# A change to a kernel

A Trainium2 kernel in raw Bass. Each change is traced through the code before it is run; then its result is given, and at the end why.

## The inputs

From the reference program:

~~~python
kernel_name = 'mk_xattn_seq_d2_seqx_r4_ddf4c1'
~~~

The reference program's inputs, by name, type and shape:

~~~text
x: float32 [4, 512, 256]
ctx_768: float32 [4, 1601, 192]
L0_xattn_Wq1: float32 [256, 1024]
L0_xattn_Wk1: float32 [256, 1024]
L0_xattn_Wv1: float32 [256, 1024]
L0_xattn_Wo1: float32 [1024, 256]
L0_xattn_bo1: float32 [256]
L0_xattn_Wq2: float32 [256, 1024]
L0_xattn_Wk2: float32 [192, 1024]
L0_xattn_Wv2: float32 [192, 1024]
L0_xattn_Wo2: float32 [1024, 256]
L0_xattn_bo2: float32 [256]
L0_xattn_Wp: float32 [256, 2048]
L0_xattn_bp: float32 [2048]
L0_xattn_Wf: float32 [1024, 256]
L0_xattn_bf: float32 [256]
L0_xattn_g1: float32 [256]
L0_xattn_b1: float32 [256]
L0_xattn_g2: float32 [256]
L0_xattn_b2: float32 [256]
L0_xattn_g3: float32 [256]
L0_xattn_b3: float32 [256]
L1_xattn_sq_w: float32 [256, 256]
L1_xattn_sk_w: float32 [256, 256]
L1_xattn_sv_w: float32 [256, 256]
L1_xattn_so_w: float32 [256, 256]
L1_xattn_so_b: float32 [256]
L1_xattn_cq_w: float32 [256, 256]
L1_xattn_ck_w: float32 [192, 256]
L1_xattn_cv_w: float32 [192, 256]
L1_xattn_co_w: float32 [256, 256]
L1_xattn_co_b: float32 [256]
L1_xattn_n1_g: float32 [256]
L1_xattn_n1_b: float32 [256]
L1_xattn_n2_g: float32 [256]
L1_xattn_n2_b: float32 [256]
L1_xattn_n3_g: float32 [256]
L1_xattn_n3_b: float32 [256]
L1_xattn_n4_g: float32 [256]
L1_xattn_n4_b: float32 [256]
L1_xattn_f1_w1: float32 [256, 1024]
L1_xattn_f1_b1: float32 [1024]
L1_xattn_f1_w2: float32 [1024, 256]
L1_xattn_f1_b2: float32 [256]
L1_xattn_f2_w1: float32 [256, 1024]
L1_xattn_f2_b1: float32 [1024]
L1_xattn_f2_w2: float32 [1024, 256]
L1_xattn_f2_b2: float32 [256]
~~~

## The kernel

This version passes the check below. Parts that the changes do not touch are left out, as marked.

~~~python
from contextlib import ExitStack
import concourse.bass as bass
from concourse import mybir
F32 = mybir.dt.float32
F32R = mybir.dt.float32r
ALU = mybir.AluOpType
ACT = mybir.ActivationFunctionType
AX = mybir.AxisListType
P = 128
B = 4
NQ = 512
DIM = 256
KT = DIM // P
CTX = 192
CROWS = 2 * P
CREST = CTX - P
SC = 1601
SCP = SC + 1
HEADS = 16
FF = 1024
FT = FF // P
EPS = 1e-5
BANK = 512
class Attention:
    def __init__(self, name, layer, keys, cross):
        self.name, self.layer, self.keys, self.cross = name, layer, keys, cross
        self.dh = 64 if layer == 0 else 16
# ... lines 28 to 31 left out
        self.NG = B * self.groups_b
        self.kp = keys + keys % 2
        self.NC = -(-keys // P)
        self.NCP = -(-self.NC // 2)
        self.U = self.NCP * self.G
        self.scale = self.dh ** -0.5
        self.NB = -(-keys // BANK)
        self.blk = keys if self.NB == 1 else 402
        self.block_at = [0] if self.NB == 1 else [0, 400, 800, keys - 402]
        self.rows = self.inner // self.groups_b
    def chunk_rows(self, c):
        return min(P, self.keys - c * P)
    def pair(self, cp):
        return [c for c in (2 * cp, 2 * cp + 1) if c < self.NC]
SELF0 = Attention("self0", 0, NQ, False)
CROSS0 = Attention("cross0", 0, SC, True)
SELF1 = Attention("self1", 1, NQ, False)
CROSS1 = Attention("cross1", 1, SC, True)
VECTORS = [("L0_xattn_bo1", 2), ("L0_xattn_bo2", 2), ("L0_xattn_bp", 16), ("L0_xattn_bf", 2),
           ("L0_xattn_g1", 2), ("L0_xattn_b1", 2), ("L0_xattn_g2", 2), ("L0_xattn_b2", 2),
           ("L0_xattn_g3", 2), ("L0_xattn_b3", 2), ("L1_xattn_so_b", 2), ("L1_xattn_co_b", 2),
           ("L1_xattn_n1_g", 2), ("L1_xattn_n1_b", 2), ("L1_xattn_n2_g", 2), ("L1_xattn_n2_b", 2),
           ("L1_xattn_n3_g", 2), ("L1_xattn_n3_b", 2), ("L1_xattn_n4_g", 2), ("L1_xattn_n4_b", 2),
           ("L1_xattn_f1_b1", 8), ("L1_xattn_f1_b2", 2), ("L1_xattn_f2_b1", 8), ("L1_xattn_f2_b2", 2)]
VEC_AT, _n = {}, 0
for _name, _w in VECTORS:
    VEC_AT[_name] = _n
    _n += _w
NVEC = _n
def words(ap):
    return ap.bitcast(F32) if ap.dtype == F32R else ap
class Program:
    def __init__(self, nc, ins, out, keep):
        self.nc, self.ins, self.out, self.keep = nc, ins, out, keep
        self.phase_sems, self.old_sems, self.handles, self.old_handles = ExitStack(), ExitStack(), [], []
        def dram(name, shape, dt):
            return nc.dram_tensor(name, shape, dt, kind="Internal").ap()
        self.x = dram("x_scratch", [B, P, KT, NQ], F32)
        self.q, self.k, self.v, self.o = {}, {}, {}, {}
        for a in (SELF0, CROSS0, SELF1, CROSS1):
            self.q[a.name] = [dram(f"q_{p}_{a.name}", [a.NG, a.rows, NQ], F32) for p in ("hi", "lo")]
            self.k[a.name] = [dram(f"k_{p}_{a.name}", [a.NG, a.rows, a.kp], F32) for p in ("hi", "lo")]
            self.v[a.name] = dram(f"v_{a.name}", [a.NG, P, a.NC, P], F32)
            self.o[a.name] = [dram(f"o_{p}_{a.name}", [a.NG, P, NQ], F32) for p in ("hi", "lo")]
        self.vec = self.sbuf("vectors", [P, NVEC], F32)
        self.ones = self.sbuf("ones", [P, P], F32)
        self.mean_ones = self.sbuf("mean_ones", [P, P], F32)
        self.ident = self.sbuf("ident", [P, P], F32)
        self.den_pick = self.sbuf("den_pick", [P, 4], F32)
    def sbuf(self, name, shape, dt):
        return self.keep.enter_context(self.nc.sbuf_tensor(name, shape, dt))
    def sem(self, name):
        handle = self.phase_sems.enter_context(self.nc.semaphore(name))
        self.handles.append(handle)
        return handle
    def start_phase(self):
        self.old_sems.close()
        self.old_sems, self.old_handles = self.phase_sems, self.handles
        self.phase_sems, self.handles = ExitStack(), []
    def clear_old(self, pool):
        for handle in self.old_handles:
            pool.sem_clear(handle)
    def vcol(self, name, t):
        at = VEC_AT[name] + t
        return self.vec[:, at:at + 1]
def setup_phase(pr):
    nc = pr.nc
    pr.start_phase()
    vec_loaded, const_step = pr.sem("vec_loaded"), pr.sem("const_step")
    with ExitStack() as st:
        block = st.enter_context(nc.Block())
        @block.sync
        def _(sp):
            sp.dma_start(pr.vec[:], pr.ins["vec"]).then_inc(vec_loaded, 16)
            sp.wait_ge(vec_loaded, 16)
        @block.gpsimd
        def _(pool):
            nc.gpsimd.memset(pr.ones[:], 1.0)
            nc.gpsimd.memset(pr.mean_ones[:], 1.0 / DIM)
            nc.gpsimd.memset(pr.ident[:], 0.0).then_inc(const_step, 1)
            nc.gpsimd.memset(pr.den_pick[:], 0.0).then_inc(const_step, 1)
            pool.wait_ge(const_step, 2)
            nc.gpsimd.affine_select(out=pr.ident[:], in_=pr.ident[:], compare_op=ALU.not_equal, fill=1.0,
                                    base=0, pattern=[[-1, P]], channel_multiplier=1).then_inc(const_step, 1)
            nc.gpsimd.affine_select(out=pr.den_pick[:], in_=pr.den_pick[:], compare_op=ALU.not_equal, fill=1.0,
                                    base=-16, pattern=[[-32, 4]], channel_multiplier=1).then_inc(const_step, 1)
            pool.wait_ge(const_step, 4)
def project_phase(pr, name, after=None, ff=None, attn=None, x_in=None, x_out=None):
    nc = pr.nc
# ... lines 121 to 124 left out
    cross = a is not None and a.cross
# ... lines 126 to 129 left out
    NV = a.NC if attn else 0
    AHEAD = {("mean", 0), ("var", 0), ("scale", 0), ("shift", 0), ("after", 0), ("after", 1), ("residual", 0)}
# ... lines 132 to 135 left out
    vs = [("v", ch) for ch in range(NV)]
# ... lines 137 to 159 left out
    def d_tiles(kind):
        return {"mean": 1, "var": 1, "q": 1, "k": 1, "out": 1, "gate": int(geglu)}.get(kind, 0)
    def a_tiles(kind):
        return {"gate": 1, "v": vhalf}.get(kind, 0)
    PRE = 2
    ND, NA = sum(d_tiles(k) for k, _ in order), sum(a_tiles(k) for k, _ in order)
    GR = 2 if geglu else 3
    NAB = 2 if after else 4
    NSPLIT = qt * (1 + len(kcols))
    SPL = 4
    VPL = 4 if cross and ff else 2
# ... lines 171 to 173 left out
    def ln_no(ln, b):
        return b * n_ln + ln
    def last_ln():
        return n_ln - 1
    def sem(what):
        return pr.sem(f"{name}_{what}")
    w_raw = [sem(f"w_raw{s}") for s in range(5 + bool(ff) + geglu)]
# ... lines 181 to 185 left out
    HALVES = [slice(0, NQ // 2), slice(NQ // 2, NQ)]
    centred = sem("centred")
    squared, inverted, rooted, scaled = sem("squared"), sem("inverted"), sem("rooted"), sem("scaled")
# ... lines 189 to 193 left out
    with ExitStack() as st:
        def sb(what, shape, dt=F32):
            return st.enter_context(nc.sbuf_tensor(f"{name}_{what}", shape, dt))
        weights = []
        def weight(which, p, t, n):
            pair = [sb(f"{which}_{h}", [p, t, n], F32R) for h in ("hi", "lo")]
            weights.append((which, pair[0], pair[1], p, t, n))
            return pair
# ... lines 202 to 230 left out
        ps = st.enter_context(nc.psum_tensor(f"{name}_ps", [P, 8, BANK], F32))
# ... lines 232 to 250 left out
        NR = len(rooms)
        def raw_piece(i):
            p, t, n = pieces[i][3:6]
            return rooms[i % NR][0:p, 0:t * n].rearrange("p (t n) -> p t n", t=t)
        block = st.enter_context(nc.Block())
        def product3(out, w, wsl, y, ysl, kts):
            n = 0
            for kt in range(kts):
                for wi, yi in ((0, 0), (0, 1), (1, 0)):
                    last = nc.tensor.matmul(out, w[wi][(slice(None), kt) + wsl], y[yi][(slice(None), kt) + ysl],
                                            start=(n == 0), stop=(n == 3 * kts - 1))
                    n += 1
            return last
        def product5(out, x_, xsl, y, ysl):
            pairs = [(x_[0][:, 0], y[0][:, 0]), (x_[0][:, 0], y[1][:, 0]), (x_[1][:, 0], y[0][:, 0]),
                     (x_[0][:, 1], y[0][:, 1])]
            rest = (x_[0], y[1]) if x_ is not c else (x_[1], y[0])
            pairs.append(tuple(t[:, 1] for t in rest))
            for n, (p_, r_) in enumerate(pairs):
                last = nc.tensor.matmul(out, p_[:, xsl], r_[:, ysl], start=(n == 0), stop=(n == 4))
            return last
        def d_count(b, d):
            return PRE + b * ND + d if b is not None else d
        def k_place(m):
            c0, w = kcols[m % len(kcols)]
            return m // len(kcols), c0, w
        @block.sync
        def _(sp):
            def load_x(b):
                sp.dma_start(x_from[:], x_in[bass.ds(b, 1)].rearrange("b p t n -> (b p) t n")).then_inc(x_loaded, 16)
            def load_o(b):
                for h in range(2):
                    sp.dma_start(words(o[h][:]), pr.o[after[0].name][h][bass.ds(b * ko, ko)]
                                 .rearrange("g p n -> p g n")).then_inc(o_loaded, 16)
            def load_context(b):
                sp.dma_start(ctx_raw[:], pr.ins["ctx"][bass.ds(b, 1)].rearrange("b p t s -> (b p) t s"))\
                    .then_inc(ctx_loaded, 16)
            def rows_of(scr, b, m, c0, w):
                flat = scr.rearrange("(b g) r s -> b (g r) s", b=B)
                return flat[bass.ds(b, 1), m * P:(m + 1) * P, c0:c0 + w].rearrange("b r s -> (b r) s")
            def store_split(b, step, d, scr, m, c0, w):
                n = split_no[step]
                sp.wait_ge(d_read, 1 + d_count(b, d) + 1)
                for part, src in zip(scr, (sp_hi, sp_lo)):
                    sp.dma_start(rows_of(part, b, m, c0, w), words(src[:, n % SPL, 0:w]))\
                        .then_inc(split_stored[n % SPL], 16)
# ... lines 297 to 357 left out
        def _(pool):
            pr.clear_old(pool)
            if attn and a.layer == 1:
                pad = v_sb[:].rearrange("p s (h m) -> p (s h) m", m=32)
                nc.gpsimd.memset(pad[:, :, 16:32], 0.0).then_inc(pad_done, 1)
                pool.wait_ge(pad_done, 1)
                nc.gpsimd.memset(pad[:, :, 16:17], 1.0).then_inc(pad_done, 1)
# ... lines 365 to 369 left out
                def d_bank():
                    if b is not None:
                        pe.wait_ge(d_read, 1 + d_count(b, max(d - 3, 0)))
                    return ps[:, d % 4, :]
                def a_bank():
                    pe.wait_ge(a_read, 1 + b * NA + max(ac - NAB + 1, 0))
                    return ps[:, 4 + ac % NAB, :]
                def statistic(src):
                    out = d_bank()
                    for kt in range(KT):
                        last = nc.tensor.matmul(out, pr.mean_ones[:], src[:, kt, :],
                                                start=(kt == 0), stop=(kt == KT - 1))
                    last.then_inc(d_tile, 1)
# ... lines 383 to 458 left out
                def u_round(m):
                    if geglu:
                        act.wait_ge(d_read, 1 + d_count(b, m + 1))
                    else:
                        act.wait_ge(a_read, 1 + b * NA + m + 1)
                    nc.scalar.copy(u[0][:, m, :], uf[:, m % GR, :]).then_inc(u_hi, 1)
# ... lines 465 to 534 left out
                def tile_here():
                    dve.wait_ge(d_tile, d_count(b, d) + 1)
                    return ps[:, d % 4, :]
                def u_low(m):
                    dve.wait_ge(u_hi, b * FT + m + 1)
                    nc.vector.tensor_tensor(u[1][:, m, :], uf[:, m % GR, :], u[0][:, m, :].bitcast(F32),
                                            ALU.subtract).then_inc(u_lo, 1)
# ... lines 542 to 627 left out
def attend_phase(pr, name, a):
    nc = pr.nc
    pr.start_phase()
    G, M, NC, NCP, U, NG, KP, NB, S = a.G, a.M, a.NC, a.NCP, a.U, a.NG, a.kp, a.NB, a.keys
    wide = a.layer == 0
    SLOTS = 3 if a.cross else 4
    RC = SLOTS
    IH = 4 * NB
    NI = IH * G
    NLOAD = 4 if wide else 8
    NLOAD2 = (3 if wide else 1) + (NC * P > S)
    PIECE = P
    E = NC * G
    MXB, SCB = (3, 3) if a.cross else (4, 2)
    assert SLOTS * NI % MXB == 0 and SLOTS * E % SCB == 0
    def chunk_step(cp, h, k):
        return 2 * G * cp + len(a.pair(cp)) * h + k
    def items_until(u):
        return min(NI, -(-(u + 1) * NI // (U - 1)))
    row_at = [min(U - 1, next(u for u in range(U) if items_until(u) >= (h + 1) * IH) + 1) for h in range(G)]
    row_at[G - 1] = U
    def value_at(j):
        return j // 2 * G + G + 1 + j % 2 * (G // 2)
    RAW_AT = value_at(NC - 1) + 1
    MERGE_AT = U + 1
    DEN_AT = U + 3 if wide else RAW_AT + 2
    DEN_COPY_AT = SPREAD_AT = INVERT_AT = DEN_AT + 1
    if wide and NCP > 2:
        RECIP_AT = [DEN_AT + 2 + k for k in range(4)]
        DIVIDE_AT = RECIP_AT[3] + 1
    elif wide:
        RECIP_AT, DIVIDE_AT = [DEN_AT + 2, DEN_AT + 4, DEN_AT + 4, DEN_AT + 5], DEN_AT + 5
    else:
        DIVIDE_AT = DEN_AT + 2
    HIGH_AT = DIVIDE_AT + 1
    LOW_AT = HIGH_AT + 1
    PEEL = max(2, LOW_AT // U)
    assert LOW_AT < (PEEL + 1) * U
    DEN_BACK, DEN_U = DEN_AT // U, DEN_AT % U
# ... lines 667 to 670 left out
    def sem(what):
        return pr.sem(f"{name}_{what}")
    loaded = [sem(f"loaded{r}") for r in range(SLOTS)]
    loaded2 = [sem(f"loaded_second{r}") for r in range(SLOTS)]
    zeros_set, first_zeros, ones_set = sem("zeros_set"), sem("first_zeros"), sem("ones_set")
    item_done, item_read, max_done = sem("item_done"), sem("item_read"), sem("max_done")
    row_done, row_copied = sem("row_done"), sem("row_copied")
    st_done, exp_done, pv_done, pv_copied = sem("st_done"), sem("exp_done"), sem("pv_done"), sem("pv_copied")
    pool_sum, dve_sum, merged = sem("pool_sum"), sem("dve_sum"), sem("merged")
    den_done, den_copied, inverted, divided = sem("den_done"), sem("den_copied"), sem("inverted"), sem("divided")
    spread = sem("spread")
    aux_read = den_copied if wide else divided
    o_hi_done, o_lo_done = sem("o_hi_done"), sem("o_lo_done")
    o_stored = [sem(f"o_stored{s}") for s in range(SLOTS)]
    with ExitStack() as st:
        def sb(what, shape, dt=F32):
            return st.enter_context(nc.sbuf_tensor(f"{name}_{what}", shape, dt))
        MR = 64 if wide else 96
        ROWS = 65 if wide else P
        kst = [sb(f"k_stack{r}", [P, G, KP], F32R) for r in range(SLOTS)]
        qst = [sb(f"q_stack{r}", [P, G, NQ], F32R) for r in range(SLOTS)]
# ... lines 692 to 694 left out
        prob = sb("prob", [P, RC, G, 2, BANK])
        blk_max = sb("blk_max", [P, SLOTS, G, 4, NB])
        row_max = sb("row_max", [P, SLOTS, G, 4, 1]) if NB > 1 else blk_max
# ... lines 698 to 701 left out
            den = sb("den", [P, SLOTS, NQ])
        else:
            inv_cols = sb("inv_cols", [P, SLOTS, 4 * G])
        o_full = sb("o_full", [P, SLOTS, NQ])
        o_hi, o_lo = sb("o_hi", [P, SLOTS, NQ], F32R), sb("o_lo", [P, SLOTS, NQ], F32R)
        mx = st.enter_context(nc.psum_tensor(f"{name}_mx", [P, MXB, BANK], F32))
        sc = st.enter_context(nc.psum_tensor(f"{name}_sc", [P, SCB, BANK], F32))
        pv = st.enter_context(nc.psum_tensor(f"{name}_pv", [P, BANK], F32))
        aux = st.enter_context(nc.psum_tensor(f"{name}_aux", [P, BANK], F32))
        block = st.enter_context(nc.Block())
        def prob_of(c, cp, h):
            return prob[:, (c * NCP + cp) % RC, h]
        def groups(eng, body, end):
            for i in range(PEEL):
                body(i // SLOTS, i % SLOTS, i)
            rounds = (NG - PEEL - end) // SLOTS
            with eng.Fori(0, rounds, 1) as q:
                for c in range(PEEL, PEEL + SLOTS):
                    body(q, c, None)
            for i in range(PEEL + SLOTS * rounds, NG):
                body(i // SLOTS, i % SLOTS, i)
        def late(u, at):
            return at // U if at % U == u else 0
        def exists(n, back):
            return n is None or n >= back
        def drain(steps):
            todo = [(g * U + at, g, step) for at, step in steps for g in range(NG - PEEL, NG)
                    if g * U + at >= NG * U]
            for _, g, step in sorted(todo, key=lambda x: x[0]):
                step(g // SLOTS, g % SLOTS)
        @block.sync
        def _(sp):
            def load(q, c):
                r, one = c % SLOTS, bass.ds(SLOTS * q + c, 1)
                k_hi, k_lo = (t[one].rearrange("g (h r) s -> r (g h) s", h=G) for t in pr.k[a.name])
                q_hi, q_lo = (t[one].rearrange("g (h r) s -> r (g h) s", h=G) for t in pr.q[a.name])
                if wide:
                    moves = [(kst[r][0:64], k_hi), (kst[r][64:128], k_lo), (qst[r][0:64], q_hi),
                             (qst[r][64:128], q_hi), (k2[r][0:64], k_hi), (q2[r][0:64], q_lo)]
                else:
                    moves = [(kst[r][16 * n:16 * n + 16], (k_hi, k_lo)[n % 2]) for n in range(4)]
                    moves += [(qst[r][16 * n:16 * n + 16], (q_hi, q_lo)[n // 2]) for n in range(4)]
                vs = pr.v[a.name][one].rearrange("g p c m -> (g p) c m")
                full = S // P
                moves.append((v[r][:, 0:full, :], vs[:, 0:full, :]))
                if full < NC:
                    rows = a.chunk_rows(full)
                    moves.append((v[r][0:rows, full:NC, :], vs[0:rows, full:NC, :]))
                assert len(moves) == NLOAD + NLOAD2
                for m, (dst, src) in enumerate(moves):
                    sp.dma_start(words(dst), src).then_inc(loaded[r] if m < NLOAD else loaded2[r], 16)
            def store(q, c):
                r, i = c % SLOTS, SLOTS * q + c
                sp.wait_ge(o_lo_done, i + 1)
                for dst, src in zip(pr.o[a.name], (o_hi, o_lo)):
                    sp.dma_start(dst[bass.ds(i, 1)].rearrange("i p n -> (i p) n"), words(src[:, r, :]))\
                        .then_inc(o_stored[r], 16)
            def main(q, c, n):
                if n != 0:
                    sp.wait_ge(pv_done, (SLOTS * q + c) * NC)
                if n is None or n + SLOTS - 1 < NG:
                    load(q, c + SLOTS - 1)
                if exists(n, LOW_AT // U):
                    store(q, c - LOW_AT // U)
            for stored in o_stored:
                sp.sem_inc(stored, 1)
            for g in range(SLOTS - 1):
                load(0, g)
            groups(sp, main, SLOTS - 1)
            for g in range(NG - LOW_AT // U, NG):
                store(g // SLOTS, g % SLOTS)
            for r in range(SLOTS):
                sp.wait_ge(o_stored[r], 1 + 32 * len(range(r, NG, SLOTS)))
        @block.gpsimd
        def _(pool):
            pr.clear_old(pool)
            for r in range(SLOTS):
                if not wide and r == 0:
                    pool.wait_ge(first_zeros, 2)
                elif not wide:
                    nc.gpsimd.memset(kst[r][64:P].bitcast(F32), 0.0).then_inc(zeros_set, 1)
                    nc.gpsimd.memset(qst[r][64:P].bitcast(F32), 0.0).then_inc(zeros_set, 1)
                    pool.wait_ge(zeros_set, 2 * r)
                nc.gpsimd.memset(k2[r][MR:MR + 1].bitcast(F32), 1.0).then_inc(ones_set, 1)
                pool.wait_ge(ones_set, r + 1)
            def main(q, c, n):
                i = SLOTS * q + c
                for m, (cp, h) in enumerate(pool_sums):
                    pool.wait_ge(exp_done, i * E + chunk_step(cp, h + 1, 0))
                    if cp == 1:
                        if n != 0:
                            pool.wait_ge(merged, (i - 1) * G + h + 1)
                        other = prob_of(c, 0, h)
                    else:
                        pool.wait_ge(pool_sum, i * len(pool_sums) + m - G + 1)
                        other = prob_sum[:, h]
                    nc.gpsimd.tensor_tensor(prob_sum[:, h], prob_of(c, cp, h), other, ALU.add)\
                        .then_inc(pool_sum, 1)
                    if NCP == 2:
                        pool.wait_ge(pool_sum, i * len(pool_sums) + m + 1)
                        if n != 0:
                            pool.wait_ge(den_done, i)
                        nc.gpsimd.tensor_tensor(chunk_sum[:, h, :], prob_sum[:, h, 0, :], prob_sum[:, h, 1, :],
                                                ALU.add).then_inc(merged, 1)
            if wide:
                groups(pool, main, 1)
        @block.tensor
        def _(pe):
            def item(q, c, n, m):
                r, i = c % SLOTS, SLOTS * q + c
                if m == 0:
                    pe.wait_ge(loaded[r], 16 * NLOAD * (q + c // SLOTS + 1))
                rows = P if wide else 96
                h, t, at = m // IH, m % IH // NB, a.block_at[m % NB]
                if not (n == 0 and m < MXB):
                    pe.wait_ge(item_read, i * NI + m - MXB + 1)
                nc.tensor.matmul(mx[:, (c * NI + m) % MXB, 0:a.blk], qst[r][0:rows, h, t * P:(t + 1) * P],
                                 kst[r][0:rows, h, at:at + a.blk], start=True, stop=True)\
                    .then_inc(item_done, 1)
            def row(q, c, h, n, dens):
                r, i = c % SLOTS, SLOTS * q + c
                if NB > 1:
                    pe.wait_ge(max_done, i * G + h + 1)
                else:
                    pe.wait_ge(item_read, i * NI + (h + 1) * IH)
                if not (n == 0 and h == 0):
                    pe.wait_ge(row_copied, i * G + h)
                if not (isinstance(dens, int) and dens <= 0):
                    pe.wait_ge(aux_read, dens)
                for t in range(4):
                    last = nc.tensor.transpose(aux[0:1, t * P:(t + 1) * P], row_max[:, r, h, t], pr.ident[:])
                last.then_inc(row_done, 1)
            def scores(q, c, u, k, n):
                r, cp, h = c % SLOTS, u // G, u % G
                ch, e = 2 * cp + k, chunk_step(cp, h, k)
                rows, k0 = a.chunk_rows(ch), ch * P
                if not (n == 0 and e < SCB):
                    pe.wait_ge(exp_done, (SLOTS * q + c) * E + e - SCB + 1)
                out = sc[0:rows, (c * E + e) % SCB, :]
                if wide:
                    nc.tensor.matmul(out, kst[r][:, h, k0:k0 + rows], qst[r][:, h, :], start=True, stop=False)
                nc.tensor.matmul(out, k2[r][0:ROWS, h, k0:k0 + rows], q2[r][0:ROWS, h, :],
                                 start=not wide, stop=True).then_inc(st_done, 1)
            def values(q, c, j):
                r, i, cp = c % SLOTS, SLOTS * q + c, j // 2
                pe.wait_ge(exp_done, i * E + min(NC, 2 * cp + 2) * G)
                if j == 0 and not (isinstance(i, int) and i == 0):
                    pe.wait_ge(pv_copied, i)
                rows = a.chunk_rows(j)
                for h in range(G):
                    last = nc.tensor.matmul(pv[h * M:(h + 1) * M, :], v[r][0:rows, j, h * M:(h + 1) * M],
                                            prob_of(c, cp, h)[0:rows, j % 2, :],
                                            start=(j == 0), stop=(j == NC - 1))
                last.then_inc(pv_done, 1)
            def denominators(q, c, rows_before):
                r, i = c % SLOTS, SLOTS * q + c
# ... lines 858 to 866 left out
                else:
                    pe.wait_ge(pv_copied, i + 1)
                    for t in range(4):
                        last = nc.tensor.matmul(aux[:, t * G:(t + 1) * G], o_full[:, r, t * P:(t + 1) * P],
                                                pr.den_pick[:], start=True, stop=True)
                last.then_inc(den_done, 1)
            def spread_inverses(q, c):
                r = c % SLOTS
                pe.wait_ge(inverted, SLOTS * q + c + 1)
                for t in range(4):
                    for h in range(G):
                        of_rows = inv_cols[:, r, t * G + h:t * G + h + 1].to_broadcast([P, M])
                        last = nc.tensor.matmul(aux[h * M:(h + 1) * M, t * P:(t + 1) * P], of_rows, pr.ident[:],
                                                start=True, stop=True)
                last.then_inc(spread, 1)
            def main(q, c, n):
                i, ahead, done = SLOTS * q + c, n != NG - 1, 0
# ... lines 884 to 891 left out
                    def next_item():
                        if todo:
                            item(q, c + 1, None, todo.pop(0))
# ... lines 895 to 927 left out
        def _(act):
            def row_copy(q, c, h):
                r, i = c % SLOTS, SLOTS * q + c
                act.wait_ge(row_done, i * G + h + 1)
                nc.scalar.activation(q2[r][MR:MR + 1, h, :], aux[0:1, :], ACT.Copy, scale=-1.0)\
                    .then_inc(row_copied, 1)
            def exps(q, c, u, known):
                i, cp, h = SLOTS * q + c, u // G, u % G
                back, cpb = -((cp - RC) // NCP), (cp - RC) % NCP
                if exists(known, back):
                    act.wait_ge(pv_done, (i - back) * NC + min(NC, 2 * cpb + 2))
                    if wide:
                        unit = (max(cpb, 1), h)
                        if unit in pool_sums:
                            act.wait_ge(pool_sum, (i - back) * len(pool_sums) + pool_sums.index(unit) + 1)
                        else:
                            act.wait_ge(dve_sum, (i - back) * len(dve_sums) + dve_sums.index(unit) + 1)
                for k, ch in enumerate(a.pair(cp)):
                    rows, e = a.chunk_rows(ch), chunk_step(cp, h, k)
                    act.wait_ge(st_done, i * E + e + 1)
                    nc.scalar.activation(prob_of(c, cp, h)[0:rows, k, :], sc[0:rows, (c * E + e) % SCB, :],
                                         ACT.Exp, scale=a.scale).then_inc(exp_done, 1)
            def raw_copy(q, c):
                i = SLOTS * q + c
                act.wait_ge(pv_done, (i + 1) * NC)
                nc.scalar.copy(o_full[:, c % SLOTS, :], pv[:]).then_inc(pv_copied, 1)
            def den_copy(q, c):
                i = SLOTS * q + c
                act.wait_ge(den_done, i + 1)
                nc.scalar.copy(den[:, c % SLOTS, :], aux[:]).then_inc(den_copied, 1)
            def high_part(q, c):
                i = SLOTS * q + c
                act.wait_ge(divided, i + 1)
                if not (isinstance(i, int) and i < SLOTS):
                    act.wait_ge(o_stored[c % SLOTS], 1 + 32 * (q + c // SLOTS))
                nc.scalar.copy(o_hi[:, c % SLOTS, :], o_full[:, c % SLOTS, :]).then_inc(o_hi_done, 1)
            steps = [(RAW_AT, raw_copy)] + [(DEN_COPY_AT, den_copy)] * wide + [(HIGH_AT, high_part)]
            def main(q, c, n):
                for u in range(U):
                    for at, step in steps:
                        if late(u, at) and exists(n, late(u, at)):
                            step(q, c - late(u, at))
                    exps(q, c, u, n)
                    if u == 0:
                        row_copy(q, c, G - 1)
                    if n != NG - 1:
                        for h in range(G):
                            if row_at[h] == u:
                                row_copy(q, c + 1, h)
            for h in range(G - 1):
                row_copy(0, 0, h)
            groups(act, main, 1)
            drain(steps)
        @block.vector
        def _(dve):
            def items(q, c, done, until):
                r, i = c % SLOTS, SLOTS * q + c
                for n in range(done, until):
                    h, t, nb = n // IH, n % IH // NB, n % NB
                    dve.wait_ge(item_done, i * NI + n + 1)
                    nc.vector.reduce_max(blk_max[:, r, h, t, nb:nb + 1], mx[:, (c * NI + n) % MXB, 0:a.blk], AX.X)\
                        .then_inc(item_read, 1)
                    if NB > 1 and n % IH == IH - 1:
                        dve.wait_ge(item_read, i * NI + n + 1)
                        nc.vector.reduce_max(row_max[:, r, h, :, 0], blk_max[:, r, h], AX.X)\
                            .then_inc(max_done, 1)
            def last_sums(q, c):
                i = SLOTS * q + c
                for n, (cp, h) in enumerate(dve_sums):
                    rows = a.chunk_rows(2 * cp)
                    dve.wait_ge(exp_done, i * E + chunk_step(cp, h + 1, 0))
                    dve.wait_ge(pool_sum, i * len(pool_sums) + len(pool_sums) - G + h + 1)
                    nc.vector.tensor_tensor(prob_sum[0:rows, h, 0, :], prob_sum[0:rows, h, 0, :],
                                            prob_of(c, cp, h)[0:rows, 0, :], ALU.add).then_inc(dve_sum, 1)
            def merge(q, c):
                i = SLOTS * q + c
                if not (isinstance(i, int) and i == 0):
                    dve.wait_ge(den_done, i)
                for h in range(G):
                    dve.wait_ge(pool_sum, i * len(pool_sums) + len(pool_sums) - G + h + 1)
                    dve.wait_ge(dve_sum, i * len(dve_sums) + h + 1)
                    nc.vector.tensor_tensor(chunk_sum[:, h, :], prob_sum[:, h, 0, :], prob_sum[:, h, 1, :],
                                            ALU.add).then_inc(merged, 1)
            def invert(q, c, k):
                dve.wait_ge(den_copied, SLOTS * q + c + 1)
                piece = den[:, c % SLOTS, k * PIECE:(k + 1) * PIECE]
                nc.vector.reciprocal(piece, piece).then_inc(inverted, 1)
            def invert_columns(q, c):
                dve.wait_ge(den_done, SLOTS * q + c + 1)
                nc.vector.reciprocal(inv_cols[:, c % SLOTS, :], aux[:, 0:4 * G]).then_inc(inverted, 1)
            def divide(q, c):
                i = SLOTS * q + c
                if wide:
                    dve.wait_ge(inverted, 4 * (i + 1))
                    inv = den[:, c % SLOTS, :]
                else:
                    dve.wait_ge(spread, i + 1)
                    inv = aux[:]
                dve.wait_ge(pv_copied, i + 1)
                nc.vector.tensor_tensor(o_full[:, c % SLOTS, :], o_full[:, c % SLOTS, :], inv, ALU.mult)\
                    .then_inc(divided, 1)
            def low_part(q, c):
                i = SLOTS * q + c
                dve.wait_ge(o_hi_done, i + 1)
                if not (isinstance(i, int) and i < SLOTS):
                    dve.wait_ge(o_stored[c % SLOTS], 1 + 32 * (q + c // SLOTS))
                nc.vector.tensor_tensor(o_lo[:, c % SLOTS, :], o_full[:, c % SLOTS, :],
                                        o_hi[:, c % SLOTS, :].bitcast(F32), ALU.subtract).then_inc(o_lo_done, 1)
            steps = [(U, last_sums), (MERGE_AT, merge)] * bool(dve_sums)
            if wide:
                steps += [(at, lambda q, c, k=k: invert(q, c, k)) for k, at in enumerate(RECIP_AT)]
            else:
                steps += [(INVERT_AT, invert_columns)]
            steps += [(DIVIDE_AT, divide), (LOW_AT, low_part)]
            def main(q, c, n):
                done = 0
                for u in range(U):
                    extra = [(step, late(u, at)) for at, step in steps if late(u, at) and exists(n, late(u, at))]
                    until = items_until(u)
                    if not wide and extra and extra[0][0] is not low_part:
                        step, back = extra.pop(0)
                        step(q, c - back)
                    while extra or (done < until and n != NG - 1):
                        if done < until and n != NG - 1:
                            items(q, c + 1, done, done + 1)
                            done += 1
                        if extra:
                            step, back = extra.pop(0)
                            step(q, c - back)
            if not wide:
                for t in (kst[0], qst[0]):
                    nc.vector.memset(t[64:P].bitcast(F32), 0.0).then_inc(first_zeros, 1)
            items(0, 0, 0, NI)
            groups(dve, main, 1)
            drain(steps)
def build(nc, ins, out):
    with ExitStack() as keep:
        pr = Program(nc, ins, out, keep)
        w0, w1 = "L0_xattn_", "L1_xattn_"
        setup_phase(pr)
        project_phase(pr, "p0", x_in=ins["x"],
                      attn=(SELF0, w0 + "g1", w0 + "b1", w0 + "Wq1", w0 + "Wk1", w0 + "Wv1"))
        attend_phase(pr, "a0", SELF0)
        project_phase(pr, "p1", x_in=ins["x"], x_out=pr.x, after=(SELF0, w0 + "Wo1", w0 + "bo1"),
                      attn=(CROSS0, w0 + "g2", w0 + "b2", w0 + "Wq2", w0 + "Wk2", w0 + "Wv2"))
        attend_phase(pr, "a1", CROSS0)
        project_phase(pr, "p2", x_in=pr.x, x_out=pr.x, after=(CROSS0, w0 + "Wo2", w0 + "bo2"),
                      ff=("geglu", w0 + "g3", w0 + "b3", w0 + "Wp", w0 + "bp", w0 + "Wf", w0 + "bf"),
                      attn=(SELF1, w1 + "n1_g", w1 + "n1_b", w1 + "sq_w", w1 + "sk_w", w1 + "sv_w"))
        attend_phase(pr, "a2", SELF1)
        project_phase(pr, "p3", x_in=pr.x, x_out=pr.x, after=(SELF1, w1 + "so_w", w1 + "so_b"),
                      ff=("gelu", w1 + "n2_g", w1 + "n2_b", w1 + "f1_w1", w1 + "f1_b1", w1 + "f1_w2", w1 + "f1_b2"),
                      attn=(CROSS1, w1 + "n3_g", w1 + "n3_b", w1 + "cq_w", w1 + "ck_w", w1 + "cv_w"))
        attend_phase(pr, "a3", CROSS1)
        project_phase(pr, "p4", x_in=pr.x, x_out=out, after=(CROSS1, w1 + "co_w", w1 + "co_b"),
                      ff=("gelu", w1 + "n4_g", w1 + "n4_b", w1 + "f2_w1", w1 + "f2_b1", w1 + "f2_w2", w1 + "f2_b2"))
_WEIGHTS = (["L0_xattn_" + w for w in ("Wq1", "Wk1", "Wv1", "Wo1", "Wq2", "Wk2", "Wv2", "Wo2", "Wp", "Wf")]
            + ["L1_xattn_" + w for w in ("sq_w", "sk_w", "sv_w", "so_w", "cq_w", "ck_w", "cv_w", "co_w",
                                         "f1_w1", "f1_w2", "f2_w1", "f2_w2")])
def kernel(**inputs):
    import numpy as _np
    import concourse.bacc as _bacc
    from concourse import mybir as _mybir
    from concourse.bass_utils import run_bass_kernel_spmd as _run
    arr = {k: _np.asarray(v) for k, v in inputs.items()}
    def feature_major(t, p):
        return _np.ascontiguousarray(t.reshape(B, t.shape[1], -1, p).transpose(0, 3, 2, 1))
    arrays = {"x": feature_major(arr["x"], P)}
    twice = _np.r_[0:CTX, P:CTX]
    ctx = _np.zeros((B, SCP, CROWS), arr["ctx_768"].dtype)
    ctx[:, :SC] = arr["ctx_768"][:, :, twice]
    arrays["ctx"] = feature_major(ctx, P)
    arrays["vec"] = _np.ascontiguousarray(
        _np.concatenate([arr[n].reshape(w, P) for n, w in VECTORS]).T)
    for n in _WEIGHTS:
        w = arr[n]
        if n in ("L1_xattn_so_w", "L1_xattn_co_w"):
            wide = _np.zeros((HEADS, 32, DIM), w.dtype)
            wide[:, :16] = w.reshape(HEADS, 16, DIM)
            w = wide.reshape(HEADS * 32, DIM)
        if w.shape[0] == CTX:
            w = w[twice]
        arrays[n] = _np.ascontiguousarray(w)
    nc = _bacc.Bacc("TRN2", target_bir_lowering=False, num_devices=1)
    ins = {n: nc.dram_tensor(n + "_in", t.shape, _mybir.dt.from_np(t.dtype), kind="ExternalInput").ap()
           for n, t in arrays.items()}
    out = nc.dram_tensor("out_x", (B, P, KT, NQ), F32, kind="ExternalOutput").ap()
# ... lines 1115 to 1119 left out
~~~

## The check

Each version is built for the chip and then run in the instruction-level simulator with its race detector on. The run must end, and the outputs must be finite and agree with the reference within bounds. A version can fail by a data race, a semaphore race, a deadlock, NaN or inf, wrong values, a read of memory that it has not written, or a refusal by the build. The simulator fills memory that was never written with NaN and refuses most reads of bytes that still belong to an earlier tile.

## Change 1, to the kernel above

~~~diff
--- before.py
+++ after.py
@@ -73,6 +73,8 @@
             self.k[a.name] = [dram(f"k_{p}_{a.name}", [a.NG, a.rows, a.kp], F32) for p in ("hi", "lo")]
             self.v[a.name] = dram(f"v_{a.name}", [a.NG, P, a.NC, P], F32)
             self.o[a.name] = [dram(f"o_{p}_{a.name}", [a.NG, P, NQ], F32) for p in ("hi", "lo")]
+        self.maxima = [dram(f"maxima{n}", [P, 32], F32) for n in range(2)]
+        self.inverse = [dram(f"inverse{n}", [4, NQ], F32) for n in range(2)]
         self.vec = self.sbuf("vectors", [P, NVEC], F32)
         self.ones = self.sbuf("ones", [P, P], F32)
         self.mean_ones = self.sbuf("mean_ones", [P, P], F32)
@@ -1060,6 +1062,290 @@
             items(0, 0, 0, NI)
             groups(dve, main, 1)
             drain(steps)
+def attend_narrow(pr, name, a):
+    nc = pr.nc
+    pr.start_phase()
+    NC, KP, S, NB, NG = a.NC, a.kp, a.keys, a.NB, a.NG
+    SLOTS = 3 if a.cross else 4
+    RC = 4
+    PAIRS = 2 * 4 * NB
+    NI = 2 * PAIRS
+    E = 4 * NC
+    MXB, SCB = 4, 3
+    LEAD = 4 if a.cross else 5
+    OS = 3
+    T = NG * NC
+    HALF = NQ // 2
+    LAST = a.chunk_rows(NC - 1)
+    NV = 1 + (LAST < P)
+    BACK = 1 if a.cross else 2
+    INVERT_AT = NC + 4 if a.cross else 2 * NC
+    HIGH_AT = NC + 10 if a.cross else 3 * NC
+    def pairs_by(tau):
+        return min(NG * PAIRS, -(-PAIRS * (NC + LEAD + tau + 1) // NC))
+    def sem(what):
+        return pr.sem(f"{name}_{what}")
+    loaded = [sem(f"loaded{s}") for s in range(SLOTS)]
+    v_loaded = [sem(f"v_loaded{s}") for s in range(SLOTS)]
+    fill_set, minus_set, filled, pad_set = sem("fill_set"), sem("minus_set"), sem("filled"), sem("pad_set")
+    item_done, item_read, max_done, turned = sem("item_done"), sem("item_read"), sem("max_done"), sem("turned")
+    max_stored, row_loaded = ([sem(f"{what}{n}") for n in range(2)] for what in ("max_stored", "row_loaded"))
+    st_done, exp_done, pv_done, pv_copied = sem("st_done"), sem("exp_done"), sem("pv_done"), sem("pv_copied")
+    den_loaded, inv_loaded = ([sem(f"{what}{s}") for s in range(OS)] for what in ("den_loaded", "inv_loaded"))
+    inverted, inv_stored, divided = sem("inverted"), sem("inv_stored"), sem("divided")
+    o_hi_done, o_lo_done = sem("o_hi_done"), sem("o_lo_done")
+    o_stored = [sem(f"o_stored{s}") for s in range(OS)]
+    with ExitStack() as st:
+        def sb(what, shape, dt=F32):
+            return st.enter_context(nc.sbuf_tensor(f"{name}_{what}", shape, dt))
+        kst = [sb(f"k_stack{s}", [P, 2, KP], F32R) for s in range(SLOTS)]
+        qst = [sb(f"q_stack{s}", [P, 2, NQ], F32R) for s in range(SLOTS)]
+        v = [sb(f"v{s}", [P, NC, P]) for s in range(SLOTS)]
+        prob = sb("prob", [P, RC, 4, BANK])
+        blk_max = sb("blk_max", [P, 2, 16, NB]) if NB > 1 else None
+        row_max = sb("row_max", [P, 2, 32])
+        row_turned = sb("row_turned", [P, 2, 32])
+        o_full = sb("o_full", [P, OS, NQ])
+        den, inv = sb("den", [P, OS, 16]), sb("inv", [P, OS, NQ])
+        o_hi, o_lo = sb("o_hi", [P, OS, NQ], F32R), sb("o_lo", [P, OS, NQ], F32R)
+        mx = st.enter_context(nc.psum_tensor(f"{name}_mx", [P, MXB, BANK], F32))
+        sc = st.enter_context(nc.psum_tensor(f"{name}_sc", [P, SCB, BANK], F32))
+        pv = st.enter_context(nc.psum_tensor(f"{name}_pv", [P, BANK], F32))
+        block = st.enter_context(nc.Block())
+        fill = prob[0:32].rearrange("p c h n -> p (c h n)")[:, 0:2 * KP].rearrange("p (j s) -> p j s", j=2)
+        def item_of(g):
+            i, m = divmod(g, NI)
+            j, m = divmod(m, NI // 2)
+            t, m = divmod(m, 2 * NB)
+            return i, j, t, m // 2, m % 2
+        @block.sync
+        def _(sp):
+            def load_kq(n):
+                s = n % SLOTS
+                if n >= SLOTS:
+                    sp.wait_ge(st_done, (n - SLOTS + 1) * E)
+                k_hi, k_lo = (t[n].rearrange("(j x) s -> x j s", j=2) for t in pr.k[a.name])
+                q_hi, q_lo = (t[n].rearrange("(j x) s -> x j s", j=2) for t in pr.q[a.name])
+                for part, (k_, q_) in enumerate(((k_hi, q_hi), (k_lo, q_hi), (k_hi, q_lo))):
+                    sp.dma_start(words(kst[s][part:P:4]), k_).then_inc(loaded[s], 16)
+                    sp.dma_start(words(qst[s][part:P:4]), q_).then_inc(loaded[s], 16)
+            def load_v(n):
+                s, vs, full = n % SLOTS, pr.v[a.name][n], NC - (LAST < P)
+                if n >= SLOTS:
+                    sp.wait_ge(pv_done, 2 * (n - SLOTS + 1) * NC)
+                sp.dma_start(v[s][:, 0:full, :], vs[:, 0:full, :]).then_inc(v_loaded[s], 16)
+                if full < NC:
+                    sp.dma_start(v[s][0:LAST, full:NC, :], vs[0:LAST, full:NC, :]).then_inc(v_loaded[s], 16)
+            def store_maxima(n):
+                sp.wait_ge(turned, n + 1)
+                if n >= 2:
+                    sp.wait_ge(row_loaded[n % 2], 16 * (n // 2))
+                sp.dma_start(pr.maxima[n % 2], row_turned[:, n % 2, :]).then_inc(max_stored[n % 2], 16)
+            def load_maxima(n):
+                sp.wait_ge(max_stored[n % 2], 16 * (n // 2 + 1))
+                dst = qst[n % SLOTS][63:P:64].rearrange("p j (t b i) -> p (j t) b i", t=4, b=4)
+                src = pr.maxima[n % 2].rearrange("(b x c) i -> x c b i", x=4, c=8)
+                sp.dma_start(words(dst), src[0:2]).then_inc(row_loaded[n % 2], 16)
+            def load_sums(n):
+                sp.wait_ge(pv_copied, n + 1)
+                sp.dma_start(den[:, n % OS, :], o_full[16:P:32, n % OS, :].rearrange("h (x i) -> h x i", x=32))\
+                    .then_inc(den_loaded[n % OS], 16)
+            def store_inverses(n):
+                sp.wait_ge(inverted, n + 1)
+                if n >= 2:
+                    sp.wait_ge(inv_loaded[(n - 2) % OS], 16 * ((n - 2) // OS + 1))
+                sp.dma_start(pr.inverse[n % 2].rearrange("h (x i) -> (h x) i", x=32), den[:, n % OS, :])\
+                    .then_inc(inv_stored, 16)
+            def load_inverses(n):
+                sp.wait_ge(inv_stored, 16 * (n + 1))
+                if n >= OS:
+                    sp.wait_ge(divided, n - OS + 1)
+                sp.dma_start(inv[:, n % OS, :], pr.inverse[n % 2].rearrange("(h u) n -> h u n", u=1)
+                             .to_broadcast([4, 32, NQ])).then_inc(inv_loaded[n % OS], 16)
+            def store(n):
+                sp.wait_ge(o_lo_done, n + 1)
+                for dst, src in zip(pr.o[a.name], (o_hi, o_lo)):
+                    sp.dma_start(dst[n], words(src[:, n % OS, :])).then_inc(o_stored[n % OS], 16)
+            def at(step, n):
+                if 0 <= n < NG:
+                    step(n)
+            for n in range(SLOTS - 1):
+                load_kq(n)
+                load_v(n)
+            store_maxima(0)
+            load_maxima(0)
+            for i in range(NG + BACK + 1):
+                if a.cross:
+                    if i:
+                        at(load_kq, i + SLOTS - 1)
+                    at(load_sums, i - 1)
+                    if i:
+                        at(load_v, i + SLOTS - 1)
+                    at(store_inverses, i - 1)
+                    at(load_inverses, i - 1)
+                    at(store_maxima, i + 1)
+                    at(load_maxima, i + 1)
+                    at(store, i - 1)
+                else:
+                    at(store_maxima, i + 1)
+                    at(store_inverses, i - 2)
+                    at(load_maxima, i + 1)
+                    at(load_inverses, i - 2)
+                    if i or SLOTS - 1 + i < SLOTS:
+                        at(load_kq, i + SLOTS - 1)
+                    at(load_sums, i - 1)
+                    if i or SLOTS - 1 + i < SLOTS:
+                        at(load_v, i + SLOTS - 1)
+                    at(store, i - 3)
+            for s in range(OS):
+                sp.wait_ge(o_stored[s], 32 * len(range(s, NG, OS)))
+        @block.gpsimd
+        def _(pool):
+            pr.clear_old(pool)
+            nc.gpsimd.memset(fill, 0.0).then_inc(fill_set, 1)
+            pool.wait_ge(fill_set, 1)
+            nc.gpsimd.memset(fill[0:2], -1.0).then_inc(minus_set, 1)
+            nc.gpsimd.memset(row_max[:], 0.0).then_inc(pad_set, 1)
+            def divide(i):
+                pool.wait_ge(pv_copied, i + 1)
+                pool.wait_ge(inv_loaded[i % OS], 16 * (i // OS + 1))
+                nc.gpsimd.tensor_tensor(o_full[:, i % OS, :], o_full[:, i % OS, :], inv[:, i % OS, :], ALU.mult)\
+                    .then_inc(divided, 1)
+            def low_part(i):
+                pool.wait_ge(o_hi_done, i + 1)
+                nc.gpsimd.tensor_tensor(o_lo[:, i % OS, :], o_full[:, i % OS, :],
+                                        o_hi[:, i % OS, :].bitcast(F32), ALU.subtract).then_inc(o_lo_done, 1)
+            for i in range(NG):
+                divide(i)
+                low_part(i)
+        @block.tensor
+        def _(pe):
+            def maxima(p0, p1):
+                for g in range(2 * p0, 2 * p1):
+                    i, j, t, nb, r = item_of(g)
+                    if g % NI == 0:
+                        pe.wait_ge(loaded[i % SLOTS], 16 * 6 * (i // SLOTS + 1))
+                    if g == 0:
+                        pe.wait_ge(filled, 16 * 5 * SLOTS)
+                    if g >= MXB:
+                        pe.wait_ge(item_read, g - MXB + 1)
+                    rows, at = slice(64 * r, 64 * r + 63), a.block_at[nb]
+                    nc.tensor.matmul(mx[:, g % MXB, 0:a.blk], qst[i % SLOTS][rows, j, t * P:(t + 1) * P],
+                                     kst[i % SLOTS][rows, j, at:at + a.blk], start=True, stop=True)\
+                        .then_inc(item_done, 1)
+            def scores(i, ch, j):
+                if ch == 0 and j == 0:
+                    pe.wait_ge(row_loaded[i % 2], 16 * (i // 2 + 1))
+                keys = a.chunk_rows(ch)
+                for r in range(2):
+                    e = i * E + 4 * ch + 2 * j + r
+                    if e >= SCB:
+                        pe.wait_ge(exp_done, e - SCB + 1)
+                    rows = slice(64 * r, 64 * r + 64)
+                    nc.tensor.matmul(sc[0:keys, e % SCB, :], kst[i % SLOTS][rows, j, ch * P:ch * P + keys],
+                                     qst[i % SLOTS][rows, j, :], start=True, stop=True).then_inc(st_done, 1)
+            def values(tau, half):
+                i, ch = divmod(tau, NC)
+                keys, cols = a.chunk_rows(ch), slice(half * HALF, (half + 1) * HALF)
+                if ch == 0:
+                    cols = slice(0, NQ)
+                    if half == 1:
+                        return
+                if ch == 0 and half == 0:
+                    pe.wait_ge(v_loaded[i % SLOTS], 16 * NV * (i // SLOTS + 1))
+                    if i:
+                        pe.wait_ge(pv_copied, i)
+                if half == 0:
+                    pe.wait_ge(exp_done, 4 * (tau + 1))
+                for h in range(4):
+                    last = nc.tensor.matmul(pv[32 * h:32 * h + 32, cols], v[i % SLOTS][0:keys, ch, 32 * h:32 * h + 32],
+                                            prob[0:keys, tau % RC, h, cols],
+                                            start=(ch == 0), stop=(ch == NC - 1 and half == 1))
+                last.then_inc(pv_done, 2 if ch == 0 else 1)
+            maxima(0, pairs_by(-1))
+            for tau in range(T):
+                i, ch = divmod(tau, NC)
+                p0, p1 = pairs_by(tau - 1), pairs_by(tau)
+                cut = p0 + (p1 - p0 + 1) // 2
+                scores(i, ch, 0)
+                maxima(p0, cut)
+                if tau:
+                    values(tau - 1, 0)
+                scores(i, ch, 1)
+                maxima(cut, p1)
+                if tau:
+                    values(tau - 1, 1)
+            values(T - 1, 0)
+            values(T - 1, 1)
+        @block.scalar
+        def _(act):
+            def fill_rows():
+                act.wait_ge(minus_set, 1)
+                for s in range(SLOTS):
+                    act.dma_start(words(kst[s][63:P:64]), fill[0:2]).then_inc(filled, 16)
+                    for r in range(2):
+                        zero = fill[2:17]
+                        act.dma_start(words(kst[s][64 * r + 3:64 * r + 60:4]), zero).then_inc(filled, 16)
+                        act.dma_start(words(qst[s][64 * r + 3:64 * r + 60:4]), zero[:, :, 0:NQ]).then_inc(filled, 16)
+                act.wait_ge(filled, 16 * 5 * SLOTS)
+            def raw_copy(i):
+                act.wait_ge(pv_done, 2 * (i + 1) * NC)
+                if i >= OS:
+                    act.wait_ge(o_lo_done, i - OS + 1)
+                nc.scalar.copy(o_full[:, i % OS, :], pv[:]).then_inc(pv_copied, 1)
+            def high_part(i):
+                act.wait_ge(divided, i + 1)
+                if i >= OS:
+                    act.wait_ge(o_stored[i % OS], 32 * (i // OS))
+                nc.scalar.copy(o_hi[:, i % OS, :], o_full[:, i % OS, :]).then_inc(o_hi_done, 1)
+            fill_rows()
+            for tau in range(T):
+                i, ch = divmod(tau, NC)
+                if ch == 1 and i:
+                    raw_copy(i - 1)
+                if tau >= HIGH_AT and (tau - HIGH_AT) % NC == 0:
+                    high_part((tau - HIGH_AT) // NC)
+                if tau >= RC:
+                    act.wait_ge(pv_done, 2 * (tau - RC + 1))
+                keys = a.chunk_rows(ch)
+                for m in range(4):
+                    e = 4 * tau + m
+                    act.wait_ge(st_done, e + 1)
+                    nc.scalar.activation(prob[0:keys, tau % RC, m, :], sc[0:keys, e % SCB, :],
+                                         ACT.Exp, scale=a.scale).then_inc(exp_done, 1)
+            raw_copy(NG - 1)
+            for i in range((T - 1 - HIGH_AT) // NC + 1, NG):
+                high_part(i)
+        @block.vector
+        def _(dve):
+            def turn(i):
+                dve.wait_ge(item_read, (i + 1) * NI)
+                if NB > 1:
+                    nc.vector.reduce_max(row_max[:, i % 2, 0:16], blk_max[:, i % 2], AX.X).then_inc(max_done, 1)
+                    dve.wait_ge(max_done, i + 1)
+                if i >= 2:
+                    dve.wait_ge(max_stored[i % 2], 16 * (i // 2))
+                nc.vector.transpose(row_turned[:, i % 2, :], row_max[:, i % 2, :]).then_inc(turned, 1)
+            def invert(i):
+                dve.wait_ge(den_loaded[i % OS], 16 * (i // OS + 1))
+                nc.vector.reciprocal(den[:, i % OS, :], den[:, i % OS, :]).then_inc(inverted, 1)
+            def blocks(g0, g1):
+                for g in range(g0, g1):
+                    i, j, t, nb, r = item_of(g)
+                    c = 8 * r + 4 * j + t
+                    dst = blk_max[:, i % 2, c, nb:nb + 1] if NB > 1 else row_max[:, i % 2, c:c + 1]
+                    dve.wait_ge(item_done, g + 1)
+                    nc.vector.reduce_max(dst, mx[:, g % MXB, 0:a.blk], AX.X).then_inc(item_read, 1)
+                    if g % NI == NI - 1:
+                        turn(i)
+            dve.wait_ge(pad_set, 1)
+            blocks(0, 2 * pairs_by(-1))
+            for tau in range(T):
+                if tau >= INVERT_AT and (tau - INVERT_AT) % NC == 0:
+                    invert((tau - INVERT_AT) // NC)
+                blocks(2 * pairs_by(tau - 1), 2 * pairs_by(tau))
+            for i in range((T - 1 - INVERT_AT) // NC + 1, NG):
+                invert(i)
 def build(nc, ins, out):
     with ExitStack() as keep:
         pr = Program(nc, ins, out, keep)
@@ -1074,11 +1360,11 @@
         project_phase(pr, "p2", x_in=pr.x, x_out=pr.x, after=(CROSS0, w0 + "Wo2", w0 + "bo2"),
                       ff=("geglu", w0 + "g3", w0 + "b3", w0 + "Wp", w0 + "bp", w0 + "Wf", w0 + "bf"),
                       attn=(SELF1, w1 + "n1_g", w1 + "n1_b", w1 + "sq_w", w1 + "sk_w", w1 + "sv_w"))
-        attend_phase(pr, "a2", SELF1)
+        attend_narrow(pr, "a2", SELF1)
         project_phase(pr, "p3", x_in=pr.x, x_out=pr.x, after=(SELF1, w1 + "so_w", w1 + "so_b"),
                       ff=("gelu", w1 + "n2_g", w1 + "n2_b", w1 + "f1_w1", w1 + "f1_b1", w1 + "f1_w2", w1 + "f1_b2"),
                       attn=(CROSS1, w1 + "n3_g", w1 + "n3_b", w1 + "cq_w", w1 + "ck_w", w1 + "cv_w"))
-        attend_phase(pr, "a3", CROSS1)
+        attend_narrow(pr, "a3", CROSS1)
         project_phase(pr, "p4", x_in=pr.x, x_out=out, after=(CROSS1, w1 + "co_w", w1 + "co_b"),
                       ff=("gelu", w1 + "n4_g", w1 + "n4_b", w1 + "f2_w1", w1 + "f2_b1", w1 + "f2_w2", w1 + "f2_b2"))
 _WEIGHTS = (["L0_xattn_" + w for w in ("Wq1", "Wk1", "Wv1", "Wo1", "Wq2", "Wk2", "Wv2", "Wo2", "Wp", "Wf")]
~~~

### Trace

1. The diff, hunk by hunk.
   - `Program.__init__`: adds DRAM scratch `maxima0/1` [128, 32] and `inverse0/1` [4, 512].
   - New `attend_narrow`: loop constants, about 45 semaphores, tiles `kst`, `qst`, `v`, `prob`, `blk_max`, `row_max`, `row_turned`, `o_full`, `den`, `inv`, `o_hi`, `o_lo`, and PSUM `mx` (4 banks), `sc` (3), `pv` (1).
   - Sync program: preload, then one unrolled loop with separate orders for cross and self. The pool program fills, divides and takes low parts; PE, ACT and DVE are unrolled over tau.
   - `build`: phases a2 (SELF1) and a3 (CROSS1) now call `attend_narrow`.

2. Space. PSUM is 4+3+1 = 8 banks. For CROSS1 per partition: `kst` 3·2·1602·4 = 38,448 B, `qst` 12,288, `v` 3·13·512 = 19,968, `prob` 32,768, four [3, 512] tiles 24,576. The sum is about 128 KB, far below the roughly 208 KiB that the Trainium skill's SBUF page gives. It fits.

3. Row layout. Parts 0, 1 and 2 go to partitions 4x+part, with x from 0 to 31. Heads r=0 and r=1 therefore lie in partitions 0–63 and 64–127. Who writes the part 3 rows? `kst[s][64 * r + 3:64 * r + 60:4]` is 15 rows, matching `fill[2:17]`. Rows 63 and 127 of `kst` take `fill[0:2]` = -1. The same rows of `qst` come from `load_maxima`. The maxima matmul reads `slice(64 * r, 64 * r + 63)`, so it never reads row 63 before it is loaded. `filled` counts 5 DMAs per slot, matching `16 * 5 * SLOTS`, and ACT waits on it before `prob` takes an exponential. Closed.

4. Maximum row. `c = 8 * r + 4 * j + t`; after the 32×32 block transpose, partition 32b+c holds queries t·128+32b+i. The source `"(b x c) i -> x c b i"` with x=r and c=4j+t matches the destination `(j t) b i`. Columns 16–31 of `row_max` were zeroed and `pad_set` is waited on. The mapping is right. `words()` carries raw fp32 bits into an F32R row; any rounding shifts numerator and denominator of one query alike.

5. `pv` accumulation. Could half-bank matmuls clear each other's written bits? Chunk 0 writes all 512 columns with start=True, each head in its own quadrant; later halves use start=False. `pv_done` gains 2 per chunk either way, so `2 * (tau - RC + 1)` is the count after chunk tau-4. The +2 increment departs from the Trainium skill's overview, which states compute increments of 1; whether the builder refuses 2 is not shown. A small risk stays.

6. PSUM reuse. `sc` bank e%3 waits for `exp_done` e-2, and `mx` bank g%4 waits for `item_read` g-3. The two row tiles r=0 and r=1 are adjacent in issue but in different banks, and where both come to one `sc` bank (e-3 and e) the `exp_done` wait orders them, so no row-tile collision on one bank arises.

7. Output chain. `o_full` slot i%3 waits `o_lo_done` i-2. `o_hi` waits `o_stored` 32·(i//3), and `o_lo` follows through `o_hi_done`. `den` is read by `store_inverses`, and `load_inverses` waits all of `inv_stored` before the slot returns. DRAM `inverse` and `maxima` are guarded by `inv_loaded` and `row_loaded`. `load_sums` pairs [128, 16] with [4, 32, 16]; element counts are equal at 2048. No unordered pair is seen.

8. Self schedule: SLOTS=4, NC=4, PAIRS=8, `pairs_by(tau)` = 2(10+tau). The preload loads groups 0, 1, 2. The opening `maxima(0, 18)` touches groups 0, 1, 2. Group 3 begins at pair 24, at tau=3. At SP i=0, `if i or SLOTS - 1 + i < SLOTS` is 3 < 4, true, so `load_kq(3)` and `load_v(3)` are issued. `load_kq(4)` is at i=1 after `st_done` 16, and PE needs it at tau=7. Group k's inverse needs DVE tau 4k+8, and `high_part(k)` comes at ACT tau 4k+12. The last store, n=15, is at i=18, inside `range(NG + 3)` with NG=16. All groups are loaded, and a2 runs through.

9. Cross schedule: SLOTS = 3, NC = 13, PAIRS = 32, E = 52, LEAD = 4. The preload `for n in range(SLOTS - 1)` loads groups 0 and 1 only. Which iteration loads group 2? The cross branch reads
   `if i:` / `at(load_kq, i + SLOTS - 1)`.
   For i=0 the index would be 2, but the condition is false. For i=1 it is 3, for i=2 it is 4, for i=3 it is 5. `load_v` has the same guard. No call with n=2 exists in the cross branch, unlike the self branch, whose second condition admits i=0.

10. Could another increment satisfy PE instead? At g=128, the first item of group 2, `pe.wait_ge(loaded[i % SLOTS], 16 * 6 * (i // SLOTS + 1))` is `loaded[2]` ≥ 96. Only `load_kq` increments `loaded`, and slot 2 next comes with n=5 at SP i=3.

11. Run to that point. `pairs_by(-1)` = ceil(32·17/13) = 42, within groups 0 and 1. `pairs_by(8)` = 32·26/13 = 64, so groups 0 and 1 are finished at tau=8 and `turned` reaches 2. SP at i=0 completes `store_maxima(1)` and `load_maxima(1)`. At tau=9, `pairs_by(9)` = ceil(66.5) = 67; after `scores(0, 9, 0)` PE enters `maxima(64, ...)` and waits on `loaded[2]`, whose value is 0.

12. Can SP move on to n=5? At i=1 its first step is `load_kq(3)`, with `sp.wait_ge(st_done, 52)`. PE has issued 4·9+2 = 38 score matmuls and its queue is stopped. SP waits for PE's `st_done`, and PE waits for an increment that SP would give two iterations later. Nothing else increments either semaphore. ACT stops for `st_done` 39 and DVE for `item_done` 129. The cycle holds on every schedule. Hidden lines give the group count, but four batches already make it exceed 2, so group 2 always exists.

13. Weighing. The certain fault is the missing load of group 2 in a3: a hang at tau=9, before any bad value could leave the phase. The lesser doubts are the +2 increment and the unequal DMA shapes; either would be a refusal, and no line shows one. The forecast is a deadlock.

Verdict before the run: it deadlocks (chance of passing: 3 in 100).

### Result

The version deadlocked.

~~~text
DeadlockException: Deadlock detected!
simulate(): machine quiescent with 19 timeline(s) still parked — deadlock:
  core 0 I-18793: parked on SemWait { wait: SyncWait { sync_type: semaphore, id: 230, ant_name: Some("a3_st_done"), wait_mode: sem_ge_imm, wait_value: Some(52), wait_reg: None }, receive_overhead_ns: 0 }
  core 0 I-19212: parked on SemWait { wait: SyncWait { sync_type: semaphore, id: 227, ant_name: Some("a3_pv_copied"), wait_mode: sem_ge_imm, wait_value: Some(1), wait_reg: None }, receive_overhead_ns: 8 }
  core 0 I-19692: parked on SemWait { wait: SyncWait { sync_type: semaphore, id: 179, ant_name: Some("a3_loaded2"), wait_mode: sem_ge_imm, wait_value: Some(96), wait_reg: None }, receive_overhead_ns: 12 }
  core 0 I-24972: parked on SemWait { wait: SyncWait { sync_type: semaphore, id: 230, ant_name: Some("a3_st_done"), wait_mode: sem_ge_imm, wait_value: Some(39), wait_reg: None }, receive_overhead_ns: 8 }
  core 0 I-27115: parked on SemWait { wait: SyncWait { sync_type: semaphore, id: 238, ant_name: Some("a3_item_done"), wait_mode: sem_ge_imm, wait_value: Some(129), wait_reg: None }, receive_overhead_ns: 7 }
[cut]
~~~

## Trying a fix

Step 9 found it: with no `load_kq(2)`, PE is parked on `a3_loaded2` at 96, sync on `a3_st_done` at 52, while 39 and 129 hold ACT and DVE. The repair must issue group 2 at i=0; `load_v` has the same guard and needs the same cure.

~~~diff
--- before.py
+++ after.py
@@ -1177,9 +1177,7 @@
             for i in range(NG + BACK + 1):
                 if a.cross:
-                    if i:
-                        at(load_kq, i + SLOTS - 1)
+                    at(load_kq, i + SLOTS - 1)
                     at(load_sums, i - 1)
-                    if i:
-                        at(load_v, i + SLOTS - 1)
+                    at(load_v, i + SLOTS - 1)
                     at(store_inverses, i - 1)
                     at(load_inverses, i - 1)
~~~

At i=0 both calls take n=2, which is below SLOTS, so neither waits, and slot 2 is still free. Group i+2 is then requested in iteration i, while PE first needs it at tau 13i+9; the preceding sync waits need only earlier work. Counts per slot stay 96 for `loaded` and 32 for `v_loaded`. What remains is a value error or race later in a3, which the hang would have hidden. Chance of passing: 88 in 100.

The patched version passed the check.

The run confirms that a3 ends and the outputs agree; the patched version was not run on a chip. The patch cures the fault and gives up no overlap and no part of the change. "The repair must issue group 2 at i=0" is too narrow: extending the cross preload to group 2 would also do. The `load_v` hunk was not tested alone. The self branch needs no mend, since its guard already admits i=0.

## Why change 1 failed

The deciding rule comes from the code: a wait is never met when the only increments that could meet it stand behind a wait that needs the parked engine. Here the next `load_kq` on slot 2, for group 5, stands behind sync's wait for `st_done` at 52. Before the change `attend_phase` was protected because its `if n != 0:` guarded only the `pv_done` wait, so the first round still called `load(q, c + SLOTS - 1)`. The new cross branch put the load itself under `if i:`. By the same waits a chip would hang too (not run).

The trace in hindsight. The forecast was right, and steps 9 to 12 decided it. Step 1 is false in "about 45 semaphores": the `sem` calls make 38 for SELF1 (SLOTS = 4) and 36 for CROSS1 (SLOTS = 3). Step 8's "with NG=16" rests on the left-out `__init__` lines; step 12 needed only that NG exceeds 2. Step 4's remark on rounding is an argument, not a printed line. The runs settle that the build accepts the `pv_done` increment of 2 and the [128, 16] against [4, 32, 16] DMA. The patched version keeps both.

To carry over. When a loader is split into a preload and a guarded steady loop, list every index each branch issues, for each slot count, and match it against the first consumer's wait.
